# A change to a kernel

A Trainium2 kernel in raw Bass. Each change is traced through the code before it is run; then its result is given, and at the end why.

## The inputs

From the reference program:

~~~python
kernel_name = 'mk_cond_seq_d4_seqx_r4_7ec04a'
~~~

The reference program's inputs, by name, type and shape:

~~~text
x: float32 [4, 512, 256]
condB_gatescore: float32 [4]
itok_B_0_15: int32 [4]
itok_B_0_7: int32 [4]
itok_B_34_63: int32 [4]
fside_Bx16xSxS_0: float32 [4, 16, 512, 512]
mask_Bx1xSxS_bk0: bool [4, 1, 512, 512]
L0_cond_Wq: float32 [256, 256]
L0_cond_bq: float32 [256]
L0_cond_Wk: float32 [256, 256]
L0_cond_bk: float32 [256]
L0_cond_Wv: float32 [256, 256]
L0_cond_bv: float32 [256]
L0_cond_Wo: float32 [256, 256]
L0_cond_bo: float32 [256]
L0_cond_W1: float32 [256, 1024]
L0_cond_b1: float32 [1024]
L0_cond_W2: float32 [1024, 256]
L0_cond_b2: float32 [256]
L0_cond_gamma1: float32 [256]
L0_cond_beta1: float32 [256]
L0_cond_gamma2: float32 [256]
L0_cond_beta2: float32 [256]
L1_cond_down_W: float32 [64, 256]
L1_cond_down_b: float32 [64]
L1_cond_up_W: float32 [256, 64]
L1_cond_up_b: float32 [256]
L1_cond_expert_W: float32 [16, 64, 64]
L1_cond_expert_b: float32 [16, 64]
L1_cond_domain_emb: float32 [16, 64]
L1_cond_ln_gamma: float32 [256]
L1_cond_ln_beta: float32 [256]
L2_cond_Wi: float32 [8, 256, 1024]
L2_cond_bi: float32 [8, 1024]
L2_cond_Wo: float32 [8, 1024, 256]
L2_cond_bo: float32 [8, 256]
L2_cond_gamma: float32 [8, 256]
L2_cond_beta: float32 [8, 256]
L3_cond_W_ada: float32 [256, 512]
L3_cond_b_ada: float32 [512]
L3_cond_Wq: float32 [256, 256]
L3_cond_bq: float32 [256]
L3_cond_Wk: float32 [256, 256]
L3_cond_bk: float32 [256]
L3_cond_Wv: float32 [256, 256]
L3_cond_bv: float32 [256]
L3_cond_Wo: float32 [256, 256]
L3_cond_bo: float32 [256]
L3_cond_W1: float32 [256, 1024]
L3_cond_b1: float32 [1024]
L3_cond_W2: float32 [1024, 256]
L3_cond_b2: float32 [256]
L3_cond_g2: float32 [256]
L3_cond_beta2: float32 [256]
~~~

## The kernel

This version passes the check below. Parts that the changes do not touch are left out, as marked.

~~~python
from contextlib import ExitStack
import concourse.bass as bass
from concourse import mybir
P = 128
B, S, D, F = 4, 512, 256, 1024
H, DH = 16, 16
NT = S // P
ND = D // P
NF = F // P
A = 64
E16, E8 = 16, 8
GH = 4
HH = H // 2
UNITS = H * NT
QUADS = UNITS // GH
BATCH = 4 * GH
BATCHES = UNITS // BATCH
PT_RING = 8
ROW_RING = 32
BIAS_RING = 6
NEG = -1e30
# ... lines 22 to 27 stand in the diff
F32 = mybir.dt.float32
BF16 = mybir.dt.bfloat16
I32 = mybir.dt.int32
U8 = mybir.dt.uint8
TWO_PI = 6.283185307179586
PI_HI = 6.28125
PI_MID = round((TWO_PI - PI_HI) * 2 ** 23) / 2 ** 23
PI_LO = TWO_PI - PI_HI - PI_MID
PI_LIMIT = 3.1415925
ROUND = 12582912.0
RSQRT_MAGIC = 1597463007.0
ATTENTIONS = [(0, 0), (1, 0), (2, 0), (0, 1), (3, 0), (1, 1), (2, 1), (3, 1)]
ATT = {sl: a for a, sl in enumerate(ATTENTIONS)}
# ... lines 41 to 54 left out
def at(tick, engine, step, *args):
    EVENTS.append((tick, engine, step, args))
# ... lines 57 to 69 left out
    if k == 6:
        at(t + 6, "p", "res_l3", s)
def plan_turn(t, s, k):
# ... lines 73 to 82 stand in the diff
            at(u + 3, "a", "mid", s, l, i)
            at(u + 4, "v", "lo", s, l, i)
            at(u + 4, "sp", "parts", s, l, i)
    at(t + 2, "pe", "v", s, l, 0)
    at(t + 3, "v", "v", s, l, 0)
    at(t + 4, "pe", "v", s, l, 1)
    at(t + 5, "v", "v", s, l, 1)
def plan_ffn(t, s, f):
# ... lines 91 to 93 left out
    for i in range(NT):
        at(t + 9 + i, "pe", "ff_out", s, f, i)
    at(t + 11, "v", "ff_add", s, f, 0)
    at(t + 13, "v", "ff_add", s, f, 1)
def plan_out(t, s, l):
# ... lines 99 to 107 stand in the diff
    t += 17
    at(t, "pe", "turn_expert", s)
    plan_turn(t, s, 2)
    at(t + 1, "v", "expert", s)
    at(t + 3, "pe", "down", s)
    at(t + 3, "a", "down", s)
    at(t + 5, "pe", "expert", s)
# ... lines 115 to 122 left out
def qkv3(t, s):
    plan_turn(t, s, 4)
    plan_qkv(t + 3, s, 1)
def block3(t, s):
    plan_turn(t, s, 5)
    plan_ffn(t + 3, s, 2)
# ... lines 129 to 137 stand in the diff
    [(11, qkv3, 1), (12, norm(6), 0), (23, block2, 2), (40, block3, 0), (41, norm(4), 2), (48, norm(5), 2)],
    [(11, qkv3, 2), (12, norm(1), 3), (23, block0, 3), (48, norm(3), 3), (55, block2, 3)],
    [(9, norm(4), 3), (16, norm(5), 3), (23, norm(6), 1), (24, qkv3, 3), (36, block3, 1)],
    [(9, norm(6), 2), (15, block3, 2)],
    [(9, norm(6), 3), (15, block3, 3)],
]
# ... lines 144 to 155 stand in the diff
for _a, _stages in enumerate(BESIDE):
    if _a:
        plan_out(UNITS * _a + OUTPUT_AT[_a], *ATTENTIONS[_a - 1])
    for _t, _plan, _s in _stages:
        _plan(UNITS * _a + _t, _s)
# ... lines 161 to 164 left out
def plan_loads():
    ffns = sorted((first_tick("pe", "hidden", s, f), s, f) for s in range(B) for f in range(3))
    for n, (_, s, f) in enumerate(ffns):
        if n:
            _, s0, f0 = ffns[n - 1]
# ... lines 170 to 185 left out
    for t, e, step, args in EVENTS:
# ... lines 187 to 193 left out
    for _, _, k in found:
# ... lines 195 to 208 left out
def copy_sides():
    load = {}
    for t, e, step, _ in EVENTS:
# ... lines 212 to 215 left out
    for U in range(ALL_UNITS):
# ... lines 217 to 221 left out
        side = a < v
        if side:
            a += 0.5 + 1.4 * n
        else:
            v += 0.8 + 1.5 * n
        sides.append(side)
# ... lines 228 to 235 stand in the diff
def build(nc, T, out):
    with ExitStack() as ctx:
        def sb(name, shape, dt=F32):
            return ctx.enter_context(nc.sbuf_tensor(name, shape, dt))
        def sem(name):
            return ctx.enter_context(nc.semaphore(name))
        ident = sb("ident", [P, P])
        causal = sb("causal", [P, P], BF16)
        identb = sb("identb", [P, P], BF16)
        wq = [sb(f"wq{l}", [P, ND, D]) for l in range(2)]
# ... lines 246 to 248 left out
        bqk = [sb(f"bqk{l}", [P, 4]) for l in range(2)]
# ... lines 250 to 266 left out
        idx = sb("idx", [1, 2 * B], I32)
# ... lines 268 to 271 left out
        qs = sb("qs", [P, H, S], BF16)
        ks = sb("ks", [P, H, S], BF16)
        va = [sb(f"va{i}", [P, NT, HH, 3, DH]) for i in range(2)]
        pT = sb("pT", [P, PT_RING, NT, P])
        gT = sb("gT", [P, NF, S])
        bias = sb("bias", [P, BIAS_RING, 2, S])
# ... lines 278 to 284 left out
        spread = sb("spread", [P, 2 * P])
        ctxn = sb("ctxn", [P, ND, S])
        parts = [gT[:, 0:6, :].rearrange("p n t -> p (n t)").bitcast(BF16)[:, 3 * S * i:3 * S * (i + 1)]
# ... lines 288 to 295 left out
        scratch = bias[:].rearrange("p r h k -> p (r h) k")
        w_ada = scratch[:, 0:2, :]
        b_ada = scratch[0:B, 2, :]
# ... lines 299 to 314 stand in the diff
        setup_a = sem("setup_a")
        setup_t = sem("setup_t")
        ada_out = sem("ada_out")
        x_in = [sem(f"x_in{s}") for s in range(B)]
# ... lines 319 to 335 left out
        lo_done = sem("lo_done")
        parts_out = [sem(f"parts_out{i}") for i in range(4)]
        stack_in = [sem(f"stack_in{i}") for i in range(2)]
# ... lines 339 to 365 left out
        def unit(U):
            a, u = divmod(U, UNITS)
            l = ATTENTIONS[a][1]
            c, t, e, j = u // (2 * NT * GH), u // (2 * GH) % NT, u // GH % 2, u % GH
            return a, l, c, t, e, j, HH * c + 2 * j + e, (t + 1) * P if l == 0 else S
        def bias_pair(U):
            return (BIASED[U // UNITS] * UNITS + U % UNITS) // 2
# ... lines 373 to 378 stand in the diff
            for _, _, step, args in sorted((t, i, st, a) for i, (t, e, st, a) in enumerate(EVENTS)
                                           if e == "p" and st.startswith("res")):
                total += NT * (2 if step == "res_l0" else 1)
                if step == name and args[0] == s:
                    return total
        def load_bias(eng, n):
            a = [x for x in BIASED if BIASED[x] == n // (UNITS // 2)][0]
            _, _, _, t, _, _, hd, _ = unit(UNITS * a + n % (UNITS // 2) * 2)
            src = T["fside_Bx16xSxS_0"][ATTENTIONS[a][0], hd:hd + 3:2, t * P:(t + 1) * P, :]
            eng.dma_start(bias[:, n % BIAS_RING, :, :], src.rearrange("h p k -> p h k")).then_inc(bias_in[n % BIAS_RING], 16)
        def stack(eng, s, l, c):
            a, hs = ATT[s, l], slice(c * HH, (c + 1) * HH)
            eng.wait_ge(parts_out[2 * c], 16 * PARTS_Q * (a + 1))
# ... lines 392 to 403 stand in the diff
            sp.dma_start(norm_w[0][:, 0:2], T["L0_cond_gamma1"].rearrange("(c p) -> p c", p=P)).then_inc(load_a, 16)
            sp.dma_start(norm_w[0][:, 2:4], T["L0_cond_beta1"].rearrange("(c p) -> p c", p=P)).then_inc(load_a, 16)
            sp.dma_start(wq[0][:], T["L0_cond_Wq"].rearrange("(c p) n -> p c n", p=P)).then_inc(load_a, 16)
            sp.dma_start(wk[0][:], T["L0_cond_Wk"].rearrange("(c p) n -> p c n", p=P)).then_inc(load_a, 16)
            for c in range(2):
                sp.dma_start(bqk[0][:, 2 * c:2 * c + 1], T["L0_cond_bq"][c * P:(c + 1) * P].unsqueeze(1)).then_inc(load_a, 16)
# ... lines 410 to 417 stand in the diff
                if f == 1:
                    e8 = sp.value_load(idx[0:1, B + s:B + s + 1], min_val=0, max_val=E8 - 1)
                    return T["L2_cond_Wi" if part == 1 else "L2_cond_Wo"][bass.ds(e8, 1)].rearrange("a d f -> (a d) f")
# ... lines 421 to 431 left out
            def parts_to_dram(s, l, i):
                a, c, is_k = ATT[s, l], i // 2, i % 2
                hs = slice(c * HH, (c + 1) * HH)
                if a:
                    sp.wait_ge(stack_in[c], 96 * a)
                sp.wait_ge(lo_done, 4 * a + i + 1)
                dram, n = (k_dram, PARTS_K) if is_k else (q_dram, PARTS_Q)
                for j in range(n):
                    sp.dma_start(dram[hs, j].rearrange("h d t -> h (d t)"),
# ... lines 441 to 446 stand in the diff
                if s:
                    sp.wait_ge(ad_act, 2 * s)
                e16 = sp.value_load(idx[0:1, s:s + 1], min_val=0, max_val=E16 - 1)
# ... lines 450 to 452 left out
            def rows(s):
# ... lines 454 to 458 left out
                e8 = sp.value_load(idx[0:1, B + s:B + s + 1], min_val=0, max_val=E8 - 1)
                sp.dma_start(b1[1][:], T["L2_cond_bi"][bass.ds(e8, 1)].rearrange("a (j p) -> p (a j)", p=P)).then_inc(rows_in, 16)
                for j, name in enumerate(["L2_cond_bo", "L2_cond_gamma", "L2_cond_beta"]):
                    sp.dma_start(l2row[:, j, :], T[name][bass.ds(e8, 1)].rearrange("a d -> (a d)").partition_broadcast(P)).then_inc(rows_in, 16)
                sp.dma_start(ada[:], ada_dram[s].partition_broadcast(P)).then_inc(rows_in, 16)
# ... lines 464 to 470 stand in the diff
                    sp.wait_ge(pt_psum, V + 1)
                    load_bias(sp, bias_pair(V) + BIAS_RING)
# ... lines 473 to 475 left out
        def _(pool):
            n_const = [0]
            def const(ins):
                n_const[0] += 1
                ins.then_inc(consts, 1)
                pool.wait_ge(consts, n_const[0])
            const(pool.memset(ident[:], 0.0))
            const(pool.affine_select(out=ident[:], in_=ident[:], compare_op=ALU.not_equal, fill=1.0, base=0,
                                     pattern=[[-1, P]], channel_multiplier=1))
# ... lines 485 to 500 stand in the diff
            late(b_ada, T["L3_cond_b_ada"].partition_broadcast(B))
            late(down_raw, T["L1_cond_down_W"])
            late(up_raw, T["L1_cond_up_W"].rearrange("(c p) a -> p c a", p=P))
            late(up_t[A:A + 1, :], T["L1_cond_up_b"].unsqueeze(0))
            late(down_b[:], T["L1_cond_down_b"].unsqueeze(1))
            late(gate[:], T["condB_gatescore"].partition_broadcast(P))
# ... lines 507 to 516 left out
            late(ln1[:, 1, :], T["L1_cond_ln_beta"].partition_broadcast(P))
            late(wq[1][:], T["L3_cond_Wq"].rearrange("(c p) n -> p c n", p=P))
            late(wk[1][:], T["L3_cond_Wk"].rearrange("(c p) n -> p c n", p=P))
            late(wv[1][:], T["L3_cond_Wv"].rearrange("(c p) n -> p c n", p=P))
            for c in range(2):
                late(bqk[1][:, 2 * c:2 * c + 1], T["L3_cond_bq"][c * P:(c + 1) * P].unsqueeze(1))
# ... lines 523 to 534 stand in the diff
            def res(ins):
                pooled[0] += 1
                ins.then_inc(res_pool, 1)
# ... lines 538 to 561 left out
            def mask_term(m):
                pool.wait_ge(mask_in[m % 2], 16 * (m // 2 + 1))
                for keys in (slice(0, PIECE), slice(PIECE, S)):
                    pool.tensor_scalar(negmask[:, m % NT, keys], maskraw[:, m % 2, keys], NEG, None, ALU.mult).then_inc(mask_neg, 1)
# ... lines 566 to 568 left out
            def mask_pair(n, t):
                pool.wait_ge(bias_in[n % BIAS_RING], 16 * (n // BIAS_RING + 1))
                for i in range(PIECES):
                    keys = slice(i % 2 * PIECE, (i % 2 + 1) * PIECE)
                    b_n = bias[:, n % BIAS_RING, i // 2, keys]
                    pool.tensor_tensor(b_n, b_n, negmask[:, t, keys], ALU.add).then_inc(masked, 1)
# ... lines 575 to 578 left out
            for U in range(FIRST, LAST + 1):
                V = U + MASK_AHEAD
# ... lines 581 to 588 left out
        def _(act):
# ... lines 590 to 600 left out
            def copy(U):
# ... lines 602 to 605 left out
                act.activation(pT[:, U % PT_RING, 0:n // P, :],
                               turn_bank[U % 2][:, 0:n].rearrange("p (k q) -> p k q", q=P),
                               ACT.Identity).then_inc(pt_a, 1)
            def spread_copy(p):
# ... lines 610 to 612 left out
                act.activation(spread[:], ctx_bank[:, 2 * P:4 * P], ACT.Identity).then_inc(spread_done, 1)
            def feature_half(s, k):
                act.wait_ge(t_psum, TURN[s, k] + 1)
                w = {0: 0, 1: 1, 5: 2}.get(k)
                if w is None:
                    act.activation(hT[:, 0, :], dense_bank[0][:], ACT.Identity).then_inc(hT_a, 1)
                else:
                    act.activation(hT[:, 0, :], dense_bank[0][:], ACT.Identity, scale=norm_w[w][:, 0:1],
                                   bias=norm_w[w][:, 2:3]).then_inc(hT_a, 1)
            def hi(s, l, i):
# ... lines 623 to 626 left out
                act.activation(parts[i][:, 0, :], dense_bank[QK_BANK[i]][:], ACT.Identity,
                               bias=bqk[l][:, i:i + 1]).then_inc(hi_done, 1)
            def mid(s, l, i):
                act.wait_ge(rest_done, 4 * ATT[s, l] + i + 1)
                act.activation(parts[i][:, 1, :], rest[i % 2], ACT.Identity).then_inc(mid_done, 1)
            def gelu(s, f, j):
# ... lines 633 to 639 left out
                act.activation(gT[:, j, :], dense_bank[FF_BANK[j]][:], ACT.Gelu_apprx_sigmoid if f == 2 else ACT.Gelu,
                               bias=b1[f][:, j:j + 1]).then_inc(g_done, 1)
            def down(s):
                act.wait_ge(ad_psum, 5 * ADAPT[s] + 2)
                act.activation(aT, dense_bank[0][0:A, :], ACT.Gelu, bias=down_b[:]).then_inc(ad_act, 1)
            def expert(s):
                act.wait_ge(ad_psum, 5 * ADAPT[s] + 3)
                act.wait_ge(ad_wt, 2 * ADAPT[s] + 2)
                act.activation(eT[0:A, :], dense_bank[1][0:A, :], ACT.Identity, bias=exp_b[:, 2:3]).then_inc(ad_act, 1)
# ... lines 649 to 662 stand in the diff
                V = U - ACT_LAG
                if 0 <= V < ALL_UNITS and ON_ACT[V]:
                    copy(V)
                if 0 <= U < ALL_UNITS:
                    exponentials(U)
                V = U - SPREAD_COPY_AT
                if 0 <= V < ALL_UNITS and V % BATCH == 0:
# ... lines 670 to 676 stand in the diff
        @block.vector
        def _(v):
            n_setup = [0]
            def step(ins):
                n_setup[0] += 1
                ins.then_inc(setup_v, 1)
                v.wait_ge(setup_v, n_setup[0])
            count = [0]
            def link(ins):
# ... lines 686 to 716 stand in the diff
                step(v.reciprocal(sin_t[:, 20:22, :], sin_t[:, 18:20, :]))
                step(v.tensor_tensor(sin_t[:, 22:24, :], sin_t[:, 20:22, :], sin_t[:, 14:16, :], ALU.mult))
                assert n_setup[0] == SETUP_SILU
            def setup_weights():
                v.wait_ge(setup_t, 3)
                step(v.tensor_tensor(ada4, dense_bank[0][0:B, :], b_ada, ALU.add))
# ... lines 723 to 736 left out
            def rsqrt(s, k, i):
                var, bits, guess, sq = nwt[:, 0, :], nwt[:, 1, :], rstd[:], nwt[:, 2, :]
                v.wait_ge(vec, chain[0] if i else count[0])
                if i == 0:
                    for t in range(NT):
                        count[0] += 1
                        ins = v.bn_aggr(mv[:, t, :], stats[:, t, :])
                        if t < NT - 1:
                            ins.then_inc(vec, 1)
                elif i == 1:
                    ins = v.tensor_scalar(var, mv[:, :, 1], 1e-12 if k == 4 else 1e-5, None, ALU.add)
                elif i == 2:
                    ins = v.tensor_scalar(bits.bitcast(I32), var.bitcast(I32), 1, None, ALU.logical_shift_right)
                elif i == 3:
                    ins = v.tensor_scalar(guess.bitcast(I32), bits.bitcast(I32), -1.0, RSQRT_MAGIC, ALU.mult, ALU.add)
                elif i % 3 == 1:
                    ins = v.tensor_tensor(sq, guess, guess, ALU.mult)
# ... lines 754 to 759 left out
                ins.then_inc(vec, 1)
# ... lines 761 to 840 left out
            def expert(s):
                v.wait_ge(ad_psum, 5 * ADAPT[s] + 1)
                v.tensor_copy(exp_wt[:], dense_bank[2][0:A, 0:A]).then_inc(ad_wt, 1)
                v.wait_ge(expert_in, 16 * EXPERT_LOADS * (s + 1))
                v.tensor_tensor(exp_b[:, 2:3], exp_b[:, 0:1], exp_b[:, 1:2], ALU.add).then_inc(ad_wt, 1)
            def up_add(s, i):
                v.wait_ge(ad_psum, 5 * ADAPT[s] + 4 + i)
                tt = slice(2 * i, 2 * i + 2)
                v.tensor_tensor(xy[s][:, tt, :], pairs(dense_bank[UP_BANK[i]]), xy[s][:, tt, :], ALU.add).then_inc(up_done, 1)
                v.wait_ge(up_done, 2 * ADAPT[s] + i + 1)
            def maxima(U):
                a, l, c, t, e, j, hd, n = unit(U)
                m = mrow[:, U % ROW_RING:U % ROW_RING + 1]
                if l == 0:
                    v.wait_ge(s_psum, U + 1)
                    v.tensor_reduce(m, score_bank[U % 2][:, 0:n], AX_X, ALU.max, negate=True).then_inc(max_done, 1)
                else:
# ... lines 858 to 860 left out
                    v.tensor_tensor_reduce(out=prob_of(U), in0=score_bank[U % 2][:], in1=prob_of(U), scale=-1.0,
                                           scalar=3e38, op0=ALU.add, op1=ALU.min, accum_out=m).then_inc(max_done, 1)
            def copy(U):
                a, l, c, t, e, j, hd, n = unit(U)
# ... lines 865 to 867 left out
                v.tensor_copy(pT[:, U % PT_RING, 0:n // P, :],
                              turn_bank[U % 2][:, 0:n].rearrange("p (k q) -> p k q", q=P)).then_inc(pt_v, 1)
            def invert(p):
# ... lines 871 to 876 left out
                v.tensor_copy(rwide[:].rearrange("p t (h r) -> p (t h) r", r=DH),
                              rinv[:].unsqueeze(2).broadcast_to([P, BATCH, DH])).then_inc(inv_done, 1)
            def normalize(p):
# ... lines 880 to 882 left out
                    v.wait_ge(wo_psum, 2 * a)
                v.wait_ge(spread_done, p + 1)
                v.tensor_tensor(ctxn[:, c, t * P:(t + 2) * P], ctx_bank[:, 0:2 * P], spread[:], ALU.mult).then_inc(ctx_norm, 1)
# ... lines 886 to 892 stand in the diff
                for name, args in small[i].get(U, []):
                    do[name](*args)
            for U in range(FIRST, max(LAST + 1, ALL_UNITS + NORM_AT + 1)):
                slot(0, U)
                V = U - VEC_LAG
# ... lines 898 to 903 left out
                V = U - SUM_AT
                if 0 <= V < ALL_UNITS and V % BATCH == 0:
                    invert(V // BATCH)
                V = U - NORM_AT
                if 0 <= V < ALL_UNITS and V % BATCH == 0:
                    normalize(V // BATCH)
                if U == 16:
                    v.wait_ge(load_b, 16 * LOADS_B)
# ... lines 912 to 915 left out
        def _(pe):
            def dense_banks_free(upto):
# ... lines 918 to 924 left out
                if upto["up"]:
                    pe.wait_ge(up_done, 2 * upto["up"])
# ... lines 927 to 930 left out
            def turn_tokens(s, k):
                dense_banks_free(issued)
                src = h if k in (0, 1, 5) else xy[s]
                for t in range(NT):
                    pe.wait_ge(tok[k], NT * NTH[s, k] + t + 1)
                    for c in range(ND):
                        mm = pe.transpose(dense_bank[c][:, t * P:(t + 1) * P], src[:, t, c * P:(c + 1) * P], ident[:])
                mm.then_inc(t_psum, 1)
# ... lines 939 to 942 left out
            def qk(s, l, i):
                if i == 0:
                    hT_ready(s, 0 if l == 0 else 4)
                if l == 0 and i == 0:
# ... lines 947 to 953 stand in the diff
                    pe.wait_ge(rest_done, 4 * ATT[s, l] + 1)
                w, c0 = (wk[l] if i % 2 else wq[l]), (i // 2) * P
                for c in range(ND):
                    mm = pe.matmul(dense_bank[QK_BANK[i]][:], w[:, c, c0:c0 + P], hT[:, c, :], start=c == 0, stop=c == ND - 1)
                mm.then_inc(qk_psum, 1)
                if i == 3:
                    issued["qkv"] += 1
            def v_rows(s, l, i):
                if i:
                    pe.wait_ge(rest_done, 4 * ATT[s, l] + 2)
                for t in (2 * i, 2 * i + 1):
                    for c in range(ND):
                        mm = pe.matmul(dense_bank[V_BANK[i]][:, (t % 2) * D:(t % 2 + 1) * D], hT[:, c, t * P:(t + 1) * P],
                                       wv[l][:, c, :], start=c == 0, stop=c == ND - 1)
                mm.then_inc(v_psum, 1)
            def project(s, l, i):
# ... lines 970 to 972 left out
                for t in (2 * i, 2 * i + 1):
                    for c in range(ND):
                        mm = pe.matmul(dense_bank[i][:, (t % 2) * D:(t % 2 + 1) * D], ctxn[:, c, t * P:(t + 1) * P],
                                       wo[l][:, c, :], start=c == 0, stop=c == ND - 1)
                mm.then_inc(wo_psum, 1)
                if i == 1:
                    issued["out"] += 1
            def hidden(s, f, j):
# ... lines 981 to 986 left out
                for c in range(ND):
                    mm = pe.matmul(dense_bank[FF_BANK[j]][:], w1[:, c, j * P:(j + 1) * P], hT[:, c, :],
                                   start=c == 0, stop=c == ND - 1)
                mm.then_inc(f1_psum, 1)
            def ff_out(s, f, t):
# ... lines 992 to 999 left out
                if t % 2:
                    mm.then_inc(f2_psum, 1)
                if t == NT - 1:
                    issued["ffn"] += 1
            def turn_expert(s):
                pe.wait_ge(expert_in, 16 * EXPERT_LOADS * (s + 1))
                pe.wait_ge(ff_done, 2 * FFN[s, 0] + 2)
                pe.transpose(dense_bank[2][0:A, 0:A], exp_w[:], ident[0:A, 0:A]).then_inc(ad_psum, 1)
            def down(s):
                hT_ready(s, 2)
                if not ADAPT[s]:
                    pe.wait_ge(setup_v, SETUP_V)
                for c in range(ND):
                    mm = pe.matmul(dense_bank[0][0:A, :], down_t[:, c, :], hT[:, c, :], start=c == 0, stop=c == ND - 1)
                mm.then_inc(ad_psum, 1)
            def expert(s):
                pe.wait_ge(ad_act, 2 * ADAPT[s] + 1)
                pe.wait_ge(ad_wt, 2 * ADAPT[s] + 1)
                pe.matmul(dense_bank[1][0:A, :], exp_wt[:], aT, start=True, stop=True).then_inc(ad_psum, 1)
            def up(s):
                pe.wait_ge(ad_act, 2 * ADAPT[s] + 2)
                for t in range(NT):
                    mm = pe.matmul(dense_bank[UP_BANK[t // 2]][:, (t % 2) * D:(t % 2 + 1) * D], eT[:, t * P:(t + 1) * P],
                                   up_t[:], start=True, stop=True)
                    if t % 2:
                        mm.then_inc(ad_psum, 1)
                issued["up"] += 1
            def setup():
                dense_banks_free(issued)
                pe.wait_ge(load_b, 16 * LOADS_B)
                pe.wait_ge(setup_v, SETUP_SILU)
                for c in range(ND):
                    mm = pe.matmul(dense_bank[0][0:B, :], sin_t[:, 22 + c, :], w_ada[:, c, :], start=c == 0, stop=c == ND - 1)
                mm.then_inc(setup_t, 1)
                for c in range(ND):
                    mm = pe.transpose(dense_bank[1][:, c * A:(c + 1) * A], down_raw[:, c * P:(c + 1) * P], ident[0:A, 0:A])
                mm.then_inc(setup_t, 1)
# ... lines 1037 to 1045 stand in the diff
                mm = pe.matmul(score_bank[U % 2][:, 0:n], qs[:, hd, t * P:(t + 1) * P], ks[:, hd, 0:n],
                               start=True, stop=l == 1)
                if l == 0:
                    mm = pe.matmul(score_bank[U % 2][:, n - P:n], identb[:], causal[:], start=False, stop=True)
                mm.then_inc(s_psum, 1)
# ... lines 1051 to 1054 left out
            def turn(U):
                a, l, c, t, e, j, hd, n = unit(U)
# ... lines 1057 to 1059 left out
                for k in range(n // P):
                    mm = pe.transpose(turn_bank[U % 2][:, k * P:(k + 1) * P], prob_of(U)[:, k * P:(k + 1) * P], ident[:])
                mm.then_inc(pt_psum, 1)
            def values(w):
                a, l, c, t, e, _, _, n = unit(GH * w)
# ... lines 1065 to 1069 left out
                for k in range(n // P):
                    for j in range(GH):
                        v_h = va[a % 2][:, k, GH * c + j, :, :].rearrange("p x d -> p (x d)")[:, e * DH:e * DH + 32]
                        mm = pe.matmul(ctx_bank[32 * j:32 * (j + 1), t % 2 * P:(t % 2 + 1) * P], v_h,
                                       pT[:, (GH * w + j) % PT_RING, k, :],
                                       start=e == 0 and k == 0, stop=e == 1 and k == n // P - 1)
                mm.then_inc(ctx_psum, 1)
            def spread_sums(p):
                pe.wait_ge(inv_done, p + 1)
                if p:
                    pe.wait_ge(spread_done, p)
                for w in range(2):
                    mm = pe.transpose(ctx_bank[:, (2 + w) * P:(3 + w) * P], rwide[:, w, :], ident[:])
# ... lines 1083 to 1089 stand in the diff
                    pe.wait_ge(consts, CONSTS)
                if 0 <= U < ALL_UNITS:
                    scores(U)
                V = U - TURN_LAG
                if 0 <= V < ALL_UNITS:
                    turn(V)
                V = U - VALUES_AT
                if 0 <= V < ALL_UNITS and V % GH == 0:
                    values(V // GH)
                V = U - SPREAD_AT
# ... lines 1100 to 1103 left out
QK_BANK = (2, 0, 1, 2)
V_BANK = (1, 0)
FF_BANK = (2, 0, 1, 2, 0, 1, 2, 0)
FF_OUT_BANK = (1, 2)
UP_BANK = (2, 0)
MASK_AHEAD = 4
PIECES = 4
PIECE = S // 2
# ... lines 1112 to 1119 stand in the diff
_NAMES += ["L0_cond_" + n for n in "Wq bq Wk bk Wv bv Wo bo W1 b1 W2 b2 gamma1 beta1 gamma2 beta2".split()]
_NAMES += ["L1_cond_" + n for n in "down_W down_b up_W up_b expert_W expert_b domain_emb ln_gamma ln_beta".split()]
_NAMES += ["L2_cond_" + n for n in "Wi bi Wo bo gamma beta".split()]
_NAMES += ["L3_cond_" + n for n in "W_ada b_ada Wq bq Wk bk Wv bv Wo bo W1 b1 W2 b2 g2 beta2".split()]
def kernel(**inputs):
# ... lines 1125 to 1131 left out
    step = np.float32(-math.log(10000.0) / (half - 1))
    arrays["freqs"] = np.exp(np.arange(half, dtype=np.float32) * step).astype(np.float32)
    T = {n: nc.dram_tensor("in_" + n, a.shape, mybir.dt.from_np(a.dtype), kind="ExternalInput").ap()
# ... lines 1135 to 1139 left out
~~~

## The check

Each version is built for the chip and then run in the instruction-level simulator with its race detector on. The run must end, and the outputs must be finite and agree with the reference within bounds. A version can fail by a data race, a semaphore race, a deadlock, NaN or inf, wrong values, a read of memory that it has not written, or a refusal by the build. The simulator fills memory that was never written with NaN and refuses most reads of bytes that still belong to an earlier tile. The race detector takes semaphore waits and drains, with what follows from them, as order. Queue order serves between TensorE's matmuls and transposes, except in the row-tile case below; on another engine it does not order a compute instruction's write after an earlier compute instruction's read, whatever the distance. It also counts as data races, when nothing orders them, two engines on one PSUM bank and 32-partition quadrant, reads included; two matmuls from different row tiles of one tiling mode into one bank and quadrant; and two Pool instructions in which different Q7 cores both read or both write the same 16 partitions, the cores being counted from each operand's start partition. A wait on an engine's compute instruction covers its earlier compute instructions. Most reads of SBUF or PSUM bytes last written under another tensor's name are refused, padding included.

## Change 1, to the kernel above

~~~diff
--- before.py
+++ after.py
@@ -22,6 +22,8 @@
 PARTS_Q = 5
 PARTS_K = 3
 STACK = [(0, 2, 0, 0), (2, 3, 1, 0), (5, 3, 2, 0)]
+PAIRS = [((q0 + j) % 3, (k0 + j) % 3) for _, n, q0, k0 in STACK for j in range(n)]
+EARLY = 2 * P
 ALU = mybir.AluOpType
 ACT = mybir.ActivationFunctionType
 AX_X = mybir.AxisListType.X
@@ -73,10 +75,10 @@
     at(t, "pe", "turn_tokens", s, k)
     at(t + 1, "v", "feature_half", s, k)
     at(t + 1, "a", "feature_half", s, k)
-def plan_qkv(t, s, l):
+def plan_qkv(t, s, l, second=6):
     for c in range(2):
         for i in (2 * c, 2 * c + 1):
-            u = t + 6 * c
+            u = t + second * c
             at(u + i % 2, "pe", "qk", s, l, i)
             at(u + 1, "a", "hi", s, l, i)
             at(u + 2, "v", "rest", s, l, i)
@@ -99,9 +101,9 @@
     for i in range(2):
         at(t + i, "pe", "project", s, l, i)
         at(t + i + 1, "v", "residual", s, l, i)
-def qkv0(t, s):
+def qkv0(t, s, second=6):
     plan_turn(t, s, 0)
-    plan_qkv(t + 3, s, 0)
+    plan_qkv(t + 3, s, 0, second)
 def block0(t, s):
     plan_turn(t, s, 1)
     plan_ffn(t + 3, s, 0)
@@ -129,9 +131,9 @@
     at(t + 17, "a", "store", s)
 def norm(k):
     return lambda t, s: plan_norm(t, s, k)
-STACKS_AT = [(-6, 5)] + [(-28, 4)] * 2 + [(-20, 4)] + [(-28, 4)] * 3 + [(-20, 4)]
+STACKS_AT = [(-2, 11)] + [(-28, 4)] * 2 + [(-20, 4)] + [(-28, 4)] * 3 + [(-20, 4)]
 BESIDE = [
-    [(0, norm(0), 1), (6, qkv0, 1), (24, norm(0), 2)],
+    [(-5, norm(0), 1), (6, qkv0, 1), (24, norm(0), 2)],
     [(11, qkv0, 2), (12, norm(1), 0), (23, block0, 0), (48, norm(3), 0), (55, block2, 0)],
     [(8, norm(4), 0), (15, norm(5), 0), (22, norm(1), 1), (23, qkv3, 0), (35, block0, 1), (42, norm(0), 3), (60, norm(3), 1)],
     [(3, block2, 1), (20, norm(4), 1), (23, qkv0, 3), (27, norm(1), 2), (34, norm(5), 1), (36, block0, 2), (61, norm(3), 2)],
@@ -144,12 +146,16 @@
 OUTPUT_AT = [None, 8, 8, 20, 8, 8, 8, 8, 8]
 for _a, (_s, _l) in enumerate(ATTENTIONS):
     for _c, _t in enumerate(STACKS_AT[_a]):
-        at(UNITS * _a + _t, "a" if _a + _c == 0 else "sp", "stack", _s, _l, _c)
+        at(UNITS * _a + _t, "sp", "stack", _s, _l, _c)
 plan_norm(-20, 0, 0)
 at(-14, "v", "setup_scale")
-qkv0(-14, 0)
-at(10, "v", "setup_angles")
-at(10, "a", "setup_sin")
+qkv0(-14, 0, 13)
+at(-12, "v", "selectors")
+at(-12, "a", "setup_sin")
+for _g in range(4):
+    at(-6 + _g, "pe", "restack", _g)
+    at(-6 + _g, "v", "restack", _g)
+    at(-6 + _g, "a", "restack", _g)
 at(20, "v", "setup_silu")
 at(21, "pe", "setup")
 at(22, "v", "setup_weights")
@@ -228,8 +234,8 @@
     return sides
 ON_ACT = copy_sides()
 COPIES_A = [sum(ON_ACT[:U]) for U in range(ALL_UNITS + 1)]
-LOADS_A = 12
-LOADS_B = 9 + 2 * 4 + 6 + 3 + 4 + 1
+LOADS_A = 10
+LOADS_B = 7 + 2 * 4 + 6 + 3 + 4 + 1
 EXPERT_LOADS = 3
 ROW_LOADS = 5
 BIAS_PAIRS = UNITS // 2 * len(BIASED)
@@ -299,16 +305,26 @@
         ada4 = scratch[0:B, 3, :]
         down_raw = scratch[0:A, 4, 0:D]
         up_raw = scratch[:, 4, D:D + ND * A].rearrange("p (c a) -> p c a", a=A)
-        sin_t = scratch[:, 5, 0:96].rearrange("p (n b) -> p n b", b=B)
-        tok_i = scratch[:, 5, 96:96 + B].bitcast(I32)
+        sin_t = scratch[:, 5, 0:100].rearrange("p (n b) -> p n b", b=B)
+        tok_i = scratch[:, 5, 100:100 + B].bitcast(I32)
         freq = scratch[:, 5, 104:105]
         q_dram = nc.dram_tensor("q_parts", (H, PARTS_Q, DH, S), BF16).ap()
         k_dram = nc.dram_tensor("k_parts", (H, PARTS_K, DH, S), BF16).ap()
+        spare = bias[:, 3, :, :].rearrange("p h k -> p (h k)")
+        select = spare[:, 0:6 * P].bitcast(BF16).rearrange("p (e x m) -> p e x m", e=2, x=6)
+        ident32 = spare[:, 6 * P:6 * P + 32]
         ada_dram = nc.dram_tensor("ada_rows", (B, 2 * D), F32).ap()
         bank = [ctx.enter_context(nc.psum_tensor(f"bank{i}", [P, S], F32)) for i in range(8)]
         score_bank, turn_bank, ctx_bank, dense_bank = bank[0:2], bank[2:4], bank[4], bank[5:8]
         load_a = sem("load_a")
         load_b = sem("load_b")
+        idx_in = sem("idx_in")
+        angle_in = sem("angle_in")
+        select_done = sem("select_done")
+        early_q = sem("early_q")
+        early_k = sem("early_k")
+        early_q_done = sem("early_q_done")
+        early_k_done = sem("early_k_done")
         consts = sem("consts")
         setup_v = sem("setup_v")
         setup_p = sem("setup_p")
@@ -373,6 +389,10 @@
         def prob_of(U):
             _, l, _, _, _, _, _, n = unit(U)
             return prob[:, U % 3, 0:n] if l == 0 else bias[:, bias_pair(U) % BIAS_RING, U % 2, :]
+        def early_heads(g):
+            return 2 * g, 2 * g + 1
+        def early_bank(g):
+            return turn_bank[g % 2], (ctx_bank, dense_bank[2])[g % 2]
         def res_count(s, layer):
             name, n = {0: ("res_l0", 2), 2: ("res_l2", 1), 3: ("res_l3", 1)}[layer]
             total = 0
@@ -392,12 +412,13 @@
             eng.wait_ge(parts_out[2 * c + 1], 16 * PARTS_K * (a + 1))
             if a:
                 eng.wait_ge(s_psum, UNITS * (a - 1) + UNITS // 2 * (c + 1))
+            cols = slice(EARLY if a + c == 0 else 0, S)
             for r, k, q0, k0 in STACK:
                 rows = slice(r * DH, (r + k) * DH)
-                eng.dma_start(qs[rows, hs, :],
-                              q_dram[hs, q0:q0 + k].rearrange("h p d t -> (p d) h t")).then_inc(stack_in[c], 16)
-                eng.dma_start(ks[rows, hs, :],
-                              k_dram[hs, k0:k0 + k].rearrange("h p d t -> (p d) h t")).then_inc(stack_in[c], 16)
+                eng.dma_start(qs[rows, hs, cols],
+                              q_dram[hs, q0:q0 + k, :, cols].rearrange("h p d t -> (p d) h t")).then_inc(stack_in[c], 16)
+                eng.dma_start(ks[rows, hs, cols],
+                              k_dram[hs, k0:k0 + k, :, cols].rearrange("h p d t -> (p d) h t")).then_inc(stack_in[c], 16)
         @block.sync
         def _(sp):
             sp.dma_start(xy[0][:], T["x"][0].rearrange("(t p) d -> p t d", p=P)).then_inc(x_in[0], 16)
@@ -410,8 +431,8 @@
                 sp.dma_start(bqk[0][:, 2 * c + 1:2 * c + 2], T["L0_cond_bk"][c * P:(c + 1) * P].unsqueeze(1)).then_inc(load_a, 16)
             sp.dma_start(wv[0][:], T["L0_cond_Wv"].rearrange("(c p) n -> p c n", p=P)).then_inc(load_a, 16)
             sp.dma_start(bv[0][:], T["L0_cond_bv"].partition_broadcast(P)).then_inc(load_a, 16)
-            sp.dma_start(idx[:, 0:B], T["itok_B_0_15"].unsqueeze(0)).then_inc(load_a, 16)
-            sp.dma_start(idx[:, B:2 * B], T["itok_B_0_7"].unsqueeze(0)).then_inc(load_a, 16)
+            sp.dma_start(idx[:, 0:B], T["itok_B_0_15"].unsqueeze(0)).then_inc(idx_in, 16)
+            sp.dma_start(idx[:, B:2 * B], T["itok_B_0_7"].unsqueeze(0)).then_inc(idx_in, 16)
             for s in range(1, B):
                 sp.dma_start(xy[s][:], T["x"][s].rearrange("(t p) d -> p t d", p=P)).then_inc(x_in[s], 16)
             def ffn_source(s, f, part):
@@ -441,6 +462,7 @@
                                  parts[i][:, j % 3, :]).then_inc(parts_out[i], 16)
             def bias_first():
                 sp.wait_ge(setup_v, SETUP_V)
+                sp.wait_ge(early_k, 4)
                 for n in range(BIAS_RING):
                     load_bias(sp, n)
             def expert(s):
@@ -464,7 +486,7 @@
             steps = dense_steps("sp")
             do = {"parts": parts_to_dram, "stack": lambda s, l, c: stack(sp, s, l, c), "w1": load_w1, "w2": load_w2,
                   "expert": expert, "rows": rows, "bias_first": bias_first}
-            sp.wait_ge(load_a, 16 * LOADS_A)
+            sp.wait_ge(idx_in, 32)
             for U in range(FIRST, LAST + 1):
                 V = U - BIAS_AT
                 if 0 <= V < ALL_UNITS and V % 2 == 1 and V // UNITS in BIASED and bias_pair(V) + BIAS_RING < BIAS_PAIRS:
@@ -485,16 +507,44 @@
             assert n_const[0] == CONST_IDENT
             def late(dst, src):
                 pool.dma_start(dst, src).then_inc(load_b, 16)
-            late(tok_i, T["itok_B_34_63"].partition_broadcast(P))
-            late(freq, T["freqs"].unsqueeze(1))
+            pool.dma_start(tok_i, T["itok_B_34_63"].partition_broadcast(P)).then_inc(angle_in, 16)
+            pool.dma_start(freq, T["freqs"].unsqueeze(1)).then_inc(angle_in, 16)
+            const(pool.memset(va[0][:], 0.0))
+            const(pool.memset(va[1][:], 0.0))
+            n_setup = [0]
+            def step(ins):
+                n_setup[0] += 1
+                ins.then_inc(setup_p, 1)
+                pool.wait_ge(setup_p, n_setup[0])
+            r = lambda i: sin_t[:, i, :]
+            def scaled(dst, src, factor, addend):
+                step(pool.tensor_scalar(r(24), src, factor, None, ALU.mult))
+                step(pool.tensor_tensor(dst, r(24), addend, ALU.add))
+            pool.wait_ge(angle_in, 32)
+            step(pool.tensor_copy(r(0), tok_i))
+            step(pool.tensor_scalar(r(2), r(0), 0.01, None, ALU.mult))
+            scaled(r(3), r(2), -64.0, r(0))
+            scaled(r(4), r(2), -32.0, r(3))
+            scaled(r(5), r(2), -4.0, r(4))
+            scaled(r(1), r(5), 0.01, r(2))
+            step(pool.tensor_scalar(r(2), r(1), 4000.0, None, ALU.mult))
+            step(pool.tensor_scalar(r(3), r(2), freq, None, ALU.mult))
+            for i, quarter in ((0, 0.0), (1, 0.25)):
+                step(pool.tensor_scalar(r(4), r(3), 1.0 / TWO_PI, quarter, ALU.mult, ALU.add))
+                step(pool.tensor_scalar(r(5), r(4), ROUND, None, ALU.add))
+                step(pool.tensor_scalar(r(6), r(5), ROUND, None, ALU.subtract))
+                scaled(r(7), r(6), -PI_HI, r(3))
+                scaled(r(8), r(6), -PI_MID, r(7))
+                scaled(r(9), r(6), -PI_LO, r(8))
+                step(pool.tensor_scalar(r(10), r(9), quarter * TWO_PI, PI_LIMIT, ALU.add, ALU.min))
+                step(pool.tensor_scalar(r(12 + i), r(10), -PI_LIMIT, None, ALU.max))
+            assert n_setup[0] == SETUP_ANGLES
             const(pool.memset(identb[:], 0.0))
             const(pool.affine_select(out=identb[:], in_=identb[:], compare_op=ALU.not_equal, fill=1.0, base=0,
                                      pattern=[[-1, P]], channel_multiplier=1))
             const(pool.memset(causal[:], 0.0))
             const(pool.affine_select(out=causal[:], in_=causal[:], compare_op=ALU.is_ge, fill=NEG, base=0,
                                      pattern=[[-1, P]], channel_multiplier=1))
-            const(pool.memset(va[0][:], 0.0))
-            const(pool.memset(va[1][:], 0.0))
             const(pool.memset(eT[A:A + 1, :], 1.0))
             assert n_const[0] == CONSTS
             late(w_ada, T["L3_cond_W_ada"].rearrange("(c p) n -> p c n", p=P))
@@ -523,12 +573,9 @@
                 late(bqk[1][:, 2 * c + 1:2 * c + 2], T["L3_cond_bk"][c * P:(c + 1) * P].unsqueeze(1))
             late(bv[1][:], T["L3_cond_bv"].partition_broadcast(P))
             pool.wait_ge(load_b, 16 * LOADS_B)
-            pool.tensor_copy(sin_t[:, 0, :], tok_i).then_inc(setup_p, 1)
-            pool.wait_ge(setup_p, 1)
-            pool.tensor_scalar(wq[1][:], wq[1][:], 0.25, None, ALU.mult).then_inc(setup_p, 1)
-            pool.wait_ge(setup_p, 2)
-            pool.tensor_scalar(bqk[1][:, 0:4:2], bqk[1][:, 0:4:2], 0.25, None, ALU.mult).then_inc(setup_p, 1)
-            pool.wait_ge(setup_p, 3)
+            step(pool.tensor_scalar(wq[1][:], wq[1][:], 0.25, None, ALU.mult))
+            step(pool.tensor_scalar(bqk[1][:, 0:4:2], bqk[1][:, 0:4:2], 0.25, None, ALU.mult))
+            assert n_setup[0] == SETUP_P
             pool.wait_ge(setup_v, SETUP_ADA)
             pool.dma_start(ada_dram, ada4).then_inc(ada_out, 16)
             pooled = [0]
@@ -649,14 +696,20 @@
             def store(s):
                 act.wait_ge(ff_done, 2 * FFN[s, 2] + 2)
                 act.dma_start(out[s].rearrange("(t p) d -> p t d", p=P), xy[s][:]).then_inc(stored, 16)
+            def restack(g):
+                act.wait_ge(early_q, g + 1)
+                act.activation(qs[:, 2 * g:2 * g + 2, 0:EARLY],
+                               early_bank(g)[0][:].rearrange("p (h t) -> p h t", h=2), ACT.Identity).then_inc(early_q_done, 1)
             def setup_sin():
-                act.wait_ge(setup_v, SETUP_ANGLES)
+                act.wait_ge(setup_p, SETUP_ANGLES)
                 act.activation(sin_t[:, 14:16, :], sin_t[:, 12:14, :], ACT.Sin).then_inc(setup_a, 1)
                 act.wait_ge(setup_a, 1)
                 act.activation(sin_t[:, 16:18, :], sin_t[:, 14:16, :], ACT.Exp, scale=-1.0).then_inc(setup_a, 1)
             steps = dense_steps("a")
             do = {"feature_half": feature_half, "stack": lambda s, l, c: stack(act, s, l, c), "hi": hi, "mid": mid, "gelu": gelu, "down": down, "expert": expert,
-                  "store": store, "setup_sin": setup_sin}
+                  "store": store, "restack": restack, "setup_sin": setup_sin}
+            act.wait_ge(consts, CONST_IDENT)
+            act.activation(spread[:, 0:P], ident[:], ACT.Identity)
             act.wait_ge(load_a, 16 * LOADS_A)
             act.wait_ge(setup_v, SETUP_SCALE)
             for U in range(FIRST, max(LAST + 1, ALL_UNITS + NORM_AT)):
@@ -670,7 +723,7 @@
                     spread_copy(V // BATCH)
                 if U == 16:
                     act.wait_ge(load_b, 16 * LOADS_B)
-                    act.wait_ge(setup_p, 3)
+                    act.wait_ge(setup_p, SETUP_P)
                 for step, args in steps.get(U, []):
                     do[step](*args)
             act.wait_ge(stored, 16 * B)
@@ -686,31 +739,23 @@
                 count[0] += 1
                 ins.then_inc(vec, 1)
                 v.wait_ge(vec, count[0])
-            r = lambda i: sin_t[:, i, :]
             def setup_scale():
                 v.wait_ge(load_a, 16 * LOADS_A)
                 step(v.tensor_scalar(wq[0][:], wq[0][:], 0.25, None, ALU.mult))
                 step(v.tensor_scalar(bqk[0][:, 0:4:2], bqk[0][:, 0:4:2], 0.25, None, ALU.mult))
                 assert n_setup[0] == SETUP_SCALE
-            def setup_angles():
-                v.wait_ge(setup_p, 1)
-                step(v.tensor_scalar(r(2), r(0), 0.01, None, ALU.mult))
-                step(v.scalar_tensor_tensor(out=r(3), in0=r(2), scalar=-64.0, in1=r(0), op0=ALU.mult, op1=ALU.add))
-                step(v.scalar_tensor_tensor(out=r(4), in0=r(2), scalar=-32.0, in1=r(3), op0=ALU.mult, op1=ALU.add))
-                step(v.scalar_tensor_tensor(out=r(5), in0=r(2), scalar=-4.0, in1=r(4), op0=ALU.mult, op1=ALU.add))
-                step(v.scalar_tensor_tensor(out=r(1), in0=r(5), scalar=0.01, in1=r(2), op0=ALU.mult, op1=ALU.add))
-                step(v.tensor_scalar(r(2), r(1), 4000.0, None, ALU.mult))
-                step(v.tensor_scalar(r(3), r(2), freq, None, ALU.mult))
-                for i, quarter in ((0, 0.0), (1, 0.25)):
-                    step(v.tensor_scalar(r(4), r(3), 1.0 / TWO_PI, quarter, ALU.mult, ALU.add))
-                    step(v.tensor_scalar(r(5), r(4), ROUND, None, ALU.add))
-                    step(v.tensor_scalar(r(6), r(5), ROUND, None, ALU.subtract))
-                    step(v.scalar_tensor_tensor(out=r(7), in0=r(6), scalar=-PI_HI, in1=r(3), op0=ALU.mult, op1=ALU.add))
-                    step(v.scalar_tensor_tensor(out=r(8), in0=r(6), scalar=-PI_MID, in1=r(7), op0=ALU.mult, op1=ALU.add))
-                    step(v.scalar_tensor_tensor(out=r(9), in0=r(6), scalar=-PI_LO, in1=r(8), op0=ALU.mult, op1=ALU.add))
-                    step(v.tensor_scalar(r(10), r(9), quarter * TWO_PI, PI_LIMIT, ALU.add, ALU.min))
-                    step(v.tensor_scalar(r(12 + i), r(10), -PI_LIMIT, None, ALU.max))
-                assert n_setup[0] == SETUP_ANGLES
+            def selectors():
+                v.wait_ge(consts, CONST_IDENT)
+                link(v.memset(select, 0.0))
+                link(v.tensor_reduce(ident32, ident[:].rearrange("p (g c) -> p c g", c=32), AX_X, ALU.add))
+                for r, parts_of in enumerate(PAIRS):
+                    for side, x in enumerate(parts_of):
+                        v.tensor_copy(select[:, :, 3 * side + x, r * DH:(r + 1) * DH],
+                                      ident32.rearrange("p (e d) -> p e d", e=2)).then_inc(select_done, 1)
+            def restack(g):
+                v.wait_ge(early_k, g + 1)
+                v.tensor_copy(ks[:, 2 * g:2 * g + 2, 0:EARLY],
+                              early_bank(g)[1][:].rearrange("p (h t) -> p h t", h=2)).then_inc(early_k_done, 1)
             def setup_silu():
                 v.wait_ge(setup_a, 2)
                 step(v.tensor_scalar(sin_t[:, 18:20, :], sin_t[:, 16:18, :], 1.0, None, ALU.add))
@@ -886,7 +931,7 @@
             steps = dense_steps("v")
             do = {"stats": stats_of, "rsqrt": rsqrt, "apply": apply, "apply_late": apply_late,
                   "feature_half": feature_half, "rest": rest_of, "lo": lo, "v": values_out, "residual": residual,
-                  "ff_add": ff_add, "expert": expert, "up_add": up_add, "setup_angles": setup_angles, "setup_scale": setup_scale,
+                  "ff_add": ff_add, "expert": expert, "up_add": up_add, "selectors": selectors, "restack": restack, "setup_scale": setup_scale,
                   "setup_silu": setup_silu, "setup_weights": setup_weights}
             small = [dense_steps(f"v{i}") for i in range(SLOTS)]
             def slot(i, U):
@@ -947,7 +992,7 @@
                     pe.wait_ge(load_a, 16 * LOADS_A)
                     pe.wait_ge(setup_v, SETUP_SCALE)
                 if l == 1 and i == 0:
-                    pe.wait_ge(setup_p, 3)
+                    pe.wait_ge(setup_p, SETUP_P)
                 if i == 2:
                     pe.wait_ge(v_done, 4 * ATT[s, l] + 2)
                 if i == 3:
@@ -1037,9 +1082,26 @@
                 for c in range(ND):
                     mm = pe.transpose(dense_bank[2][0:A, c * P:(c + 1) * P], up_raw[:, c, :], ident[:])
                 mm.then_inc(setup_t, 1)
+            def restack(g):
+                if g == 0:
+                    pe.wait_ge(lo_done, 2)
+                    pe.wait_ge(select_done, 2 * len(PAIRS))
+                if g >= 2:
+                    pe.wait_ge(early_q_done, g - 1)
+                    pe.wait_ge(early_k_done, g - 1)
+                for side, signal in ((0, early_q), (1, early_k)):
+                    for n, hd in enumerate(early_heads(g)):
+                        rows = slice(32 * g, 32 * (g + 1))
+                        for x in range(3):
+                            mm = pe.matmul(early_bank(g)[side][:, n * EARLY:(n + 1) * EARLY], select[rows, hd % 2, 3 * side + x, :],
+                                           parts[side][rows, x, 0:EARLY], start=x == 0, stop=x == 2)
+                    mm.then_inc(signal, 1)
             def scores(U):
                 a, l, c, t, e, j, hd, n = unit(U)
-                if U % (UNITS // 2) == 0:
+                if U == 0:
+                    pe.wait_ge(early_q_done, 4)
+                    pe.wait_ge(early_k_done, 4)
+                if U == 2 * HH or U % (UNITS // 2) == 0 and U:
                     pe.wait_ge(stack_in[hd // HH], 96 * (a + 1))
                 if U >= 2:
                     pe.wait_ge(p_done if unit(U - 2)[1] == 0 else max_done, U - 1)
@@ -1083,7 +1145,7 @@
                 mm.then_inc(spread_psum, 1)
             steps = dense_steps("pe")
             do = {"turn_tokens": turn_tokens, "qk": qk, "v": v_rows, "project": project, "hidden": hidden,
-                  "ff_out": ff_out, "turn_expert": turn_expert, "down": down, "expert": expert, "up": up, "setup": setup}
+                  "ff_out": ff_out, "turn_expert": turn_expert, "down": down, "expert": expert, "up": up, "setup": setup, "restack": restack}
             pe.wait_ge(consts, 2)
             for U in range(FIRST, max(LAST + 1, ALL_UNITS + NORM_AT + 1)):
                 if U == 0:
@@ -1112,8 +1174,9 @@
 CONST_IDENT = 2
 CONSTS = CONST_IDENT + 7
 SETUP_SCALE = 2
-SETUP_ANGLES = SETUP_SCALE + 5 + 2 + 2 * 8
-SETUP_SILU = SETUP_ANGLES + 3
+SETUP_ANGLES = 2 + 4 * 2 + 2 + 2 * (3 + 3 * 2 + 2)
+SETUP_P = SETUP_ANGLES + 2
+SETUP_SILU = SETUP_SCALE + 3
 SETUP_ADA = SETUP_SILU + 2
 SETUP_V = SETUP_ADA + 2
 _NAMES = ["x", "condB_gatescore", "itok_B_0_15", "itok_B_0_7", "itok_B_34_63", "fside_Bx16xSxS_0", "mask_Bx1xSxS_bk0"]
~~~

### Trace

1. Hunks in order.
- `PAIRS`, `EARLY = 256`: new constants.
- `plan_qkv`/`qkv0` gain `second`.
- `STACKS_AT[0]` becomes ticks -2 and 11; `norm(0)` for s=1 moves from 0 to -5.
- All stacks go on sp; `selectors`, `restack`, `setup_sin` are scheduled; `setup_angles` goes.
- `LOADS_A` 10, `LOADS_B` 7.
- `sin_t` has 25 rows, `tok_i` moves to 100; `select` and `ident32` sit in bias slot 3; seven new semaphores.
- `early_heads`/`early_bank` use turn banks, `ctx_bank`, `dense_bank[2]`.
- `stack` takes `cols`; idx loads signal `idx_in`; `bias_first` also waits `early_k`; sp waits `idx_in`.
- Pool computes the angles; va memsets move earlier.
- ACT: `restack`, a warm-up write to `spread`, `SETUP_P` wait. DVE: `selectors`, `restack`. PE: `restack`, new waits in `scores`. Constants at the end.

2. Counts. load_a: gamma1, beta1, wq, wk, four bqk, wv, bv = 10, matching. load_b loses tok_i and freq: 9 to 7. `idx_in` gets 32 and `angle_in` 32, each waited in full. setup_p: 2 + 4 scaled at 2 = 8, + 2, + 2·(3+6+2) = 22, total 34 = `SETUP_ANGLES`; two more give 36 = `SETUP_P`. setup_v: scale 2, silu 3, so `SETUP_SILU` = 5, matching the three steps. consts: 2 ident + 2 va + 2 identb + 2 causal + 1 eT = 9.

3. Layout. `sin_t` takes columns 0..99 and r(24) ends at 100; tok_i is 100..103, freq 104. `spare` is 1024 fp32, `select` takes 768 fp32 = 1536 bf16 = 2·6·128, ident32 is 768..799. Scratch rows 0..5 hold the printed setup data and slot 3 is rows 6,7, so there is no overlap.

4. Pool angles. `pool.wait_ge(angle_in, 32)` precedes the copy of tok_i. Every step increments setup_p and waits its own count, so every read follows its producer, across Q7 cores too. Splitting scalar_tensor_tensor keeps fp32 intermediates; factors -64, -32, -4 are exact. Row 24 is rewritten only after the preceding wait. Pool waits for no other engine here, so ACT's `wait_ge(setup_p, 34)` at tick -12 cannot form a cycle. va zeroing now comes at counts 3 and 4. The wait in `values_out` is left out; an earlier memset only makes a wait on a larger count stronger.

5. Selectors. v waits consts 2, links the memset, then links the reduce: ident32[p,c] = sum of ident[p,32g+c], one where p%32 == c. The 16 copies write distinct (3*side+x, r) blocks and only read ident32. `len(PAIRS)` = 2+3+3 = 8, so select_done reaches 16, which PE waits. Eight blocks of 16 columns cover all 128 outputs.

6. Restack values. Output partition r*16+d takes parts[side][32g+16e+d, x] only where PAIRS[r][side]==x; the other products are zero. Heads 2g and 2g+1 lie in partitions 32g..32g+31 and `hd % 2` selects e. The stack's DRAM copy uses part j%3, which is `(q0+j)%3`. One nonzero bf16 term in fp32 is copied back exactly to bf16. Both operands are bf16, K=32 from partition 32g; two heads at 256 columns fill 512 fp32, one bank. The n=1 start clears bits only after n=0's group is complete.

7. Ticks of the first attention. plan_qkv(-11, 0, 0, 13): qk 0,1 at -11,-10; hi -10; rest -9; mid -8; lo -7; qk 2,3 at 2,3; v rows at -9,-7. Restack is at -6..-3. Could parts be incomplete? `wait_ge(lo_done, 2)` covers lo for parts 0 and 1; the body of `lo` is left out, but the event order hi, rest, mid, lo is unchanged.

8. PSUM. g=0: turn_bank[0], ctx_bank. g=1: turn_bank[1], dense_bank[2]. g=2 waits both done semaphores ≥ 1, g=3 ≥ 2. That orders the ACT/DVE reads of the same bank, and orders row tile 0 before 64 and 32 before 96 through the consumers. Concurrent g=0 and g=1 use different banks. dense_bank[2] earlier held qk i=0, which was consumed before lo_done. Could qk i=3 at tick 3 overwrite bank 2 while DVE reads g=3? Its printed wait is only rest_done ≥ 1, but scores(0) at tick 0 made PE wait `early_k_done, 4`. Turn and ctx banks are reused after `early_q_done, 4` and that same wait in scores(0).

9. Scores coverage. Units 0..15 have c=0, t=0,1, n=128 or 256: columns below EARLY, heads 0..7, written by restack over all partitions. U=16 (t=2) waits stack_in[0] 96; U=32 waits stack_in[1] 96; U=64 waits 192. Six DMAs give 96. For a=0,c=0 the DMA writes columns 256..511, disjoint from restack; c=1 writes all columns of heads 8..15. Later stacks wait s_psum, which follows the early waits.

10. sp order: parts 0,1 at -7, stack c=0 at -2, parts 2,3 at 6, stack c=1 at 11, parts of s=1 at 13 and 19 waiting stack_in 96. Each producer is queued first. hi for s=1 at tick 10 overwrites parts[0]; it needs qk of s=1, issued on PE after the restack reads. Bias_first's tick is left out; its setup_v wait already ties it to tick 22. early_k = 4 protects `select` from the slot 3 load.

11. hT must last until qk 3 at tick 3. The s=1 turn is at tick 6 and feature_half waits t_psum, which follows those matmuls; the Trainium skill (TensorE page) says matmuls complete in program order. Norm for s=1 at -5 may rewrite h after the s=0 turn: v's own feature_half at -13 comes first, though its wait and apply's guard are left out. link/rsqrt share `count`, and the first norm ends before the turn at -14.

12. ACT warm-up: ident is waited. The spread write has no increment, but ACT later waits its own setup_a, which covers it before any spread_copy. Sin input rows 12,13 are complete at setup_p 34. sp dropping the load_a wait leaves its value_loads covered by idx_in; compute readers of the weights keep load_a.

13. No fault is found. The riskiest access is PE's overwrite of dense_bank[2] by qk i=3 after restack g=3, closed by `pe.wait_ge(early_k_done, 4)` in scores(0). Residual risk lies in unprinted guards around the earlier norm and the load schedule. The forecast is that the version should pass.

Verdict before the run: it passes the check (chance of passing: 80 in 100).

### Result

The version passed the check. It also gave the right result on a Trainium2 chip.

## Why change 1 passed

A near version failed with a data race:

~~~text
PsumBankConflict: PSUM bank conflict (core 0): PE WRITE(bank2) and the earlier PE WRITE(bank2) both use PSUM bank 2, partitions 0-31, and nothing orders them: the earlier instruction is PE instruction #23 and engine PE is only synchronized with PE instructions through #16. PSUM collision: two Tensor Engine matmuls from different row tiles (stationary operands at SBUF partitions 0 and 32, tiling mode 32x128) write the same PSUM bank quadrant (partitions 0-127 and 0-127) without ordering. The PE array runs different row tiles of one tiling mode concurrently; on trn2 this is NRT error 1004 (PSUM_COLLISION) at 4 or more fp32 columns per matmul and silently wrong sums at 1-2 columns.
[cut]
~~~

From that version to this one (the hunks that bear on the fault; 4 others are left out):

~~~diff
--- before.py
+++ after.py
@@ -391,6 +391,5 @@
             return prob[:, U % 3, 0:n] if l == 0 else bias[:, bias_pair(U) % BIAS_RING, U % 2, :]
         def early_heads(g):
-            h0 = 4 * (g % 2) + g // 2
-            return h0, h0 + 2
+            return 2 * g, 2 * g + 1
         def early_bank(g):
             return turn_bank[g % 2], (ctx_bank, dense_bank[2])[g % 2]
@@ -1095,5 +1092,5 @@
                 for side, signal in ((0, early_q), (1, early_k)):
                     for n, hd in enumerate(early_heads(g)):
-                        rows = slice(32 * (hd // 2), 32 * (hd // 2 + 1))
+                        rows = slice(32 * g, 32 * (g + 1))
                         for x in range(3):
                             mm = pe.matmul(early_bank(g)[side][:, n * EARLY:(n + 1) * EARLY], select[rows, hd % 2, 3 * side + x, :],
~~~

The tightest place is `restack` on PE. Its matmuls contract over 32 partitions, so each is a row tile, and both heads of a group write one bank, at `n * EARLY`. `early_heads` returns `2 * g, 2 * g + 1` and `rows = slice(32 * g, 32 * (g + 1))`, so all twelve matmuls of a group, six per side, use one row tile. TensorE queue order is then enough.

The near version took `h0, h0 + 2` with `rows` from `hd // 2`. For g=0 that is heads 0 and 2, at partitions 0 and 32, both into `turn_bank[0]`, which is bank 2. The message names exactly these: bank 2, stationary operands at 0 and 32, mode 32x128, nothing ordering them.

The deciding rule is in the check and the message, and the Trainium skill (PSUM page) agrees: different row tiles may not access one bank at the same time, and two writes from different row tiles of one tiling mode into one bank and quadrant raise error 1004 at 4 or more fp32 columns per matmul.

Across groups the row tile does change in a reused bank: 0 to 64 and 32 to 96. There `pe.wait_ge(early_q_done, g - 1)` and `pe.wait_ge(early_k_done, g - 1)` give the order, since each copy read the finished bank. Groups 0 and 1 use different banks.

The trace in hindsight. The forecast was right. Steps 6 and 8 decided it: K=32 "from partition 32g" with both heads filling one bank, then the waits that order row tile 0 before 64 and 32 before 96. The trace never stated the collision rule for the two heads inside one group, which is what the near version broke, and step 13 ranked the `dense_bank[2]` overwrite as riskier. Step 1 is false in "`LOADS_B` 7": the first term is 7, the sum is 29. Steps 4, 7, 10 and 11 rested partly on left-out code: the wait in `values_out`, the body of `lo`, the `bias_first` tick and the guards around the earlier norm. The pass settles those doubts for the checker, and the chip run gave the right result.

To carry over. When matmuls contracting over fewer than 128 partitions are packed into one PSUM bank, list the start partition of each stationary operand: writes from different row tiles of one tiling mode into the same bank and quadrant need a wait or an explicit drain between them, because TensorE queue order does not serve there.
